# A change to a kernel

A Trainium2 kernel in raw Bass for eight cores. Each change is traced through the code before it is run; then its result is given, and at the end why.

## The inputs

The reference program's inputs, by name, type and shape, before any split over the cores:

~~~text
x: float32 [2, 1024, 256]
cond_1024: float32 [2, 256]
L0_cond_W: float32 [512, 512]
L0_cond_W_b: float32 [512]
L0_cond_U: float32 [512, 256]
L0_cond_U_b: float32 [256]
L0_attn_Wq: float32 [1024, 128]
L0_attn_Wk: float32 [256, 128]
L0_attn_Wv: float32 [256, 128]
L0_attn_Wo: float32 [256, 1024]
L0_attn_q_phase_angle: float32 [16]
L0_attn_alibi_log_slopes: float32 [16]
L0_cond2_W1: float32 [256, 256]
L0_cond2_b1: float32 [256]
L0_cond2_W2: float32 [256, 256]
L0_cond2_b2: float32 [256]
L0_ffn_Wg: float32 [8, 256]
L0_ffn_bg: float32 [8]
L0_ffn_W1: float32 [8, 64, 256]
L0_ffn_W2: float32 [8, 256, 64]
~~~

## The kernel

This version passes the check below. Parts that the changes do not touch are left out, as marked.

~~~python
from contextlib import ExitStack
import concourse.bass as bass
import numpy as np
from concourse import mybir
F32 = mybir.dt.float32
F16 = mybir.dt.float16
U32 = mybir.dt.uint32
I32 = mybir.dt.int32
ACT = mybir.ActivationFunctionType
ALU = mybir.AluOpType
AX = mybir.AxisListType
P = 128
B, T, D = 2, 1024, 256
CORES = 8
STRIPES = CORES // B
ROWS = T // STRIPES
KT = D // P
G3 = 3 * D
GT = G3 // P
WSCALE = 64.0
STEPS = 16
CHUNKS = T // STEPS
QUAD = 4
# ... lines 24 to 29 left out
HEADS, GROUPS, HD = 16, 4, 64
REP = HEADS // GROUPS
INNER = HEADS * HD
IC = INNER // P
NB = T // P
KEY_CHUNKS = P // STEPS
# ... lines 36 to 46 left out
EXPERTS, RANK = 8, 64
ER = EXPERTS * RANK
MT = ER // P
QB = ROWS // P
FFN_SCALE = 2.0
TOK, POS = 0, 1
# ... lines 53 to 57 left out
def build(nc, ins, out):
    with ExitStack() as ctx:
        def sb(name, shape, dt=F32):
            return ctx.enter_context(nc.sbuf_tensor(name, shape, dt))
        kept = Kept()
        kept.ident = sb("ident", [P, P])
        kept.ident16, kept.ident_less = sb("ident16", [P, P], F16), sb("ident_less", [P, P], F16)
        kept.big_ident, kept.ident_by_key = sb("big_ident", [P, P], F16), sb("ident_by_key", [P, P], F16)
        kept.hist_hi, kept.hist_lo = (sb(name, [P, KT, NB, STEPS, KEY_CHUNKS], F16) for name in ("hist_hi", "hist_lo"))
        kept.stripe_is = sb("stripe_is", [P, STRIPES])
        kept.x_rows = sb("x_rows", [P, KT, ROWS])
        kept.wq_hi, kept.wq_lo = sb("wq_hi", [P, INNER], F16), sb("wq_lo", [P, INNER], F16)
        kept.wkv_hi, kept.wkv_lo = sb("wkv_hi", [P, 2, GROUPS * HD], F16), sb("wkv_lo", [P, 2, GROUPS * HD], F16)
        kept.woT_hi, kept.woT_lo = sb("woT_hi", [P, IC, D], F16), sb("woT_lo", [P, IC, D], F16)
        kept.w1_hi, kept.w1_lo = sb("w1_hi", [P, KT, ER], F16), sb("w1_lo", [P, KT, ER], F16)
        kept.wg_hi, kept.wg_lo = sb("wg_hi", [P, KT, EXPERTS], F16), sb("wg_lo", [P, KT, EXPERTS], F16)
        kept.w2T_hi, kept.w2T_lo = sb("w2T_hi", [P, MT, D], F16), sb("w2T_lo", [P, MT, D], F16)
        kept.bg_wide = sb("bg_wide", [P, EXPERTS])
        kept.gate = sb("gate", [P, KT])
        kept.spread = sb("spread", [64, ER], F16)
        kept.expert_no = sb("expert_no", [P, EXPERTS])
        kept.mask_q = sb("mask_q", [P, P], F16)
        kept.mask_k = sb("mask_k", [P, QW], F16)
        kept.wo_raw, kept.w1_raw, kept.w2_raw = sb("wo_raw", [P, IC, D]), sb("w1_raw", [P, KT, ER]), sb("w2_raw", [P, MT, D])
        kept.wg_raw = sb("wg_raw", [P, KT, EXPERTS])
        kept.select = sb("select", [P, STRIPES, P], F16)
        kept.q_a = sb("q_a", [P, GROUPS, NB, REP, QW], F16)
        kept.k_a = sb("k_a", [P, GROUPS, T], F16)
        kept.v_hi, kept.v_lo = sb("v_hi", [P, NB, GROUPS, 2 * HD], F16), sb("v_lo", [P, NB, GROUPS, 2 * HD], F16)
# ... lines 87 to 93 left out
        def _(sp):
            recurrence.sync(sp)
            sp.sem_inc(loaded, 1)
# ... lines 97 to 117 left out
def gru_phase(nc, ctx, sems, ins, kept):
    def sb(name, shape, dt=F32):
        return ctx.enter_context(nc.sbuf_tensor(name, shape, dt))
    def sem(name):
        return sems.enter_context(nc.semaphore(name))
    w_hi, w_lo = sb("w_hi", [P, 2 * KT, G3], F16), sb("w_lo", [P, 2 * KT, G3], F16)
    bias = sb("bias", [P, GT])
    scaled_bias = sb("scaled_bias", [P, GT])
# ... lines 126 to 152 left out
    table_out = sb("table_out", [P, 1])
    beginning = ExitStack()
    def early_sb(name, shape, dt=F32):
        return beginning.enter_context(nc.sbuf_tensor(name, shape, dt))
# ... lines 157 to 185 left out
    banks = [ctx.enter_context(nc.psum_tensor(f"gru_bank{i}", [P, 512], F32)) for i in range(8)]
    r_bank, u_bank, c_bank, cand_bank, side_bank = banks[0:2], banks[2:4], banks[4:6], banks[6], banks[7]
# ... lines 188 to 218 left out
    off_set, off_r_set, off_rh_set, off_u_set, off_z_set, off_c_set, off_kept, off_seen = (sem(name) for name in (
        "off_set", "off_r_set", "off_rh_set", "off_u_set", "off_z_set", "off_c_set", "off_kept", "off_seen"))
    verdict = {name: sem(f"verdict_{name}") for name in ("pe", "act", "dve", "pool")}
    W_PARTS = (slice(0, 2 * D), slice(2 * D, G3))
# ... lines 223 to 227 left out
    W_PIECES = [(KT * n + k, slice(D * g, D * (g + 1))) for n in range(2) for g in range(G3 // D) for k in range(KT)]
# ... lines 229 to 237 left out
    early = [(wkv_raw[:, n, :], kept.wkv_hi[:, n, :]) for n in range(2)]
    for n in range(2):
        half, cols = slice(HEADS // 2 * n, HEADS // 2 * (n + 1)), slice(512 * n, 512 * (n + 1))
        early += [(wq_turned[:, half, :, :].rearrange("p h d x -> p (h d x)"), kept.wq_hi[:, cols])]
# ... lines 242 to 246 left out
    def in_blocks(state):
        return state.rearrange("p k (b j) -> p k b j", j=KEY_CHUNKS)
# ... lines 249 to 267 left out
    def uh_number(number, s):
        return with_state(number, s) - number
    off_bank = [cand_bank, side_bank]
    layer_bank, back_bank = r_bank[1], [cand_bank, side_bank, cand_bank, u_bank[1]]
    def off_at(n):
        return off_bank[n % 2][:, :].rearrange("p (s k j) -> p s k j", s=4, k=KT)[:, n // 2 % 4, :, :]
    def quad(a, n):
        return a[:, :, QUAD * n:QUAD * (n + 1), :]
    def four_sums(bank, n):
        return bank[n % 2][:, :].rearrange("p (k q j) -> p k q j", k=KT, q=QUAD)
# ... lines 278 to 288 stand in the diff
                    one_pass()
# ... lines 290 to 295 stand in the diff
        sp.dma_start(angle[:, :], ins["angle"].broadcast_to((P, HEADS))).then_inc(angle_in, 16)
        for c in range(2):
            sp.dma_start(xT[:, :, HALF_T * c:HALF_T * (c + 1)],
                         ins["xT"].rearrange("(k p) t -> p k t", p=P)[:, :, HALF_T * c:HALF_T * (c + 1)]).then_inc(x_in[c], 16)
        sp.dma_start(kept.ident16[:, :], ins["ident16"]).then_inc(ident16_in, 16)
        for c in range(2):
            sp.wait_ge(x_in[c], 16)
        for name, at, part_in in zip(("W", "U"), W_PARTS, w_in[1]):
            sp.dma_start(w_raw[:, KT:2 * KT, at], ins[name][KT * P:2 * KT * P, :].rearrange("(k p) n -> p k n", p=P)).then_inc(part_in, 16)
        sp.dma_start(kept.ident[:, :], ins["ident"]).then_inc(ident_in, 16)
# ... lines 306 to 308 left out
        sp.dma_start(kept.stripe_is[:, :], ins["stripe_is"].broadcast_to((P, STRIPES))).then_inc(stripe_in, 16)
# ... lines 310 to 332 left out
    def run_pool(pool):
# ... lines 334 to 348 left out
        G.tensor_scalar(scaled_bias[:, :], bias[:, :], WSCALE, None, ALU.mult).then_inc(bias_set, 1)
        step(G.memset(ones[:, :], 1.0))
        def x_high(c):
            pool.wait_ge(x_in[c], 16)
            at = slice(HALF_CHUNKS * c, HALF_CHUNKS * (c + 1))
# ... lines 354 to 360 left out
        def rotation(n):
            half = slice(HEADS // 2 * n, HEADS // 2 * (n + 1))
            raw, cos_w, sin_w = wq_raw[:, half, :, :], by_head(cos[:, half], HD // 2), by_head(sin[:, half], HD // 2)
            for x, first, second, op in ((0, cos_w, sin_w, ALU.subtract), (1, sin_w, cos_w, ALU.add)):
                beside_step(6 * n + 3 * x)
                step(G.tensor_tensor(even[:, :, :], raw[:, :, :, 0], first, ALU.mult))
# ... lines 367 to 370 left out
            pool.sem_inc(rotated, 1)
        def beside_step(i):
            pool.wait_ge(fine_uh_set, min(3 + i, uh_number(PASSES - 1, 0)))
        def position_rows(j):
            g, first = divmod(2 * j, REP)
            step(G.tensor_copy(kept.q_a[64:96, g, :, first:first + 2, :],
                               slope_rest[64:96, 2 * j:2 * j + 2].rearrange("p (a h b) -> p a h b", a=1, b=1).broadcast_to((32, NB, 2, QW))))
# ... lines 378 to 393 left out
        for n in range(3):
            step(G.tensor_scalar(part[:, n, :], part[:, n, :], kept.ident[64:67, 64 + n:65 + n], None, ALU.mult))
# ... lines 396 to 404 left out
        def history():
            for q in range(STEPS):
                pool.wait_ge(hist_hi_set, q + 1)
                G.tensor_tensor(kept.hist_lo[:, :, :, q, :], in_blocks(h32[q % 2][:, :, :]), kept.hist_hi[:, :, :, q, :], ALU.subtract).then_inc(hist_lo_set, 1)
            pool.sem_inc(hist_hi_set, -STEPS)
        def weight_low(i):
# ... lines 411 to 413 left out
            else:
                pool.wait_ge(part_hi_set, i // 2 + 2)
                heads, cols = slice(4 * (i - 2), 4 * (i - 1)), slice(256 * (i - 2), 256 * (i - 1))
# ... lines 417 to 431 left out
        def sizes():
# ... lines 433 to 435 left out
            for q in range(STEPS - 1):
                pool.wait_ge(off_kept, q + 1)
                step(G.tensor_tensor(in_blocks(off_sq[:, :, :]), kept.hist_lo[:, :, :, q, :], kept.hist_lo[:, :, :, q, :], ALU.mult))
                step(G.tensor_tensor(miss_sq[:, 1, :, :], miss_sq[:, 1, :, :], off_sq[:, :, :], ALU.add))
            pool.sem_inc(off_seen, 1)
# ... lines 441 to 443 left out
    def run_act(act):
        A = nc.scalar.activation
# ... lines 446 to 455 left out
        def rough(n):
            h, m = units[n]
            act.wait_ge(xp_sums, n + 1)
            A(unit_steps(xp_hi[:, m, :, :], h), unit_sums(banks[ROUGH_BANK[n]]), ACT.Identity, bias=scaled_bias[:, m:m + 1]).then_inc(xp_hi_act, 1)
        def full(i):
            h, m = units[i]
            act.wait_ge(xp_sums, len(units) + i + 1)
            A(unit_steps(xp_lo[:, m, :, :], h), unit_sums(off_bank[i % 2]), ACT.Identity, bias=scaled_bias[:, m:m + 1]).then_inc(xp_split, 1)
# ... lines 464 to 467 left out
        A(slope[64:67, :], slope[64:67, :], ACT.Exp).then_inc(slope_exp_set, 1)
# ... lines 469 to 480 left out
        def by_key(to, of):
            blocks = of.shape[1] // P
# ... lines 483 to 514 left out
        def keep(q):
            act.wait_ge(h32_set, q + 1)
            A(kept.hist_hi[:, :, :, q, :], in_blocks(h32[q % 2][:, :, :]), ACT.Copy).then_inc(hist_hi_set, 1)
        def fine_pass(number, beside=None):
# ... lines 519 to 531 left out
            for s in range(FINE):
# ... lines 533 to 554 left out
                elif fill(full_units(number, s), 1) and beside is not None and s:
                    next(beside, None)
            if precise:
                keep_path(FINE - 1)
                fill(len(units), 2)
                act.sem_inc(r_sum, -with_state(number, last))
                for counted_up in (u_sum, c_sum_set):
                    act.sem_inc(counted_up, -fine_number(number, last))
        def scale_up(m):
            act.wait_ge(rest_set, m + 1)
            first = QUAD * m + 1
            A(rest_up[:, :, first:first + QUAD, :], quad(rest, m), ACT.Copy, scale=UP).then_inc(rest_up_set, 1)
# ... lines 567 to 589 left out
        def linear_pass(number, beside):
            before = (STEPS + 1) * number
            for l in range(STEPS + 1):
# ... lines 593 to 595 left out
                if number and l:
                    A(kept.hist_lo[:, :, :, l - 1, :], in_blocks(off_at(l)), ACT.Copy, scale=1 / UP).then_inc(off_kept, 1)
                if number == 0 and l == QUAD:
                    scale_up(QUADS - 1)
                elif l < STEPS:
                    next(beside, None)
        def one_pass():
# ... lines 603 to 613 left out
            for counted_up in (r_sum, u_sum, c_sum_set):
                act.sem_inc(counted_up, -STEPS)
        act.wait_ge(ident16_in, 16)
        A(kept.ident_less[:, :], kept.ident16[:, :], ACT.Copy, scale=-1.0).then_inc(ident_less_set, 1)
        work = preparation()
        full_done = 0
        for number in range(PASSES):
            fine_pass(number, work if number < PASSES - 1 else None)
        evaluate()
        linear_pass(0, work)
# ... lines 624 to 630 stand in the diff
            k, at = W_PIECES[i]
            if k < KT:
                dve.wait_ge(w_hi_set, 2 * KT)
            else:
                dve.wait_ge(u_hi_set, 2 * KT)
            V.scalar_tensor_tensor(out=w_lo[:, k, at], in0=w_raw[:, k, at], scalar=WSCALE, in1=w_hi[:, k, at],
                                   op0=ALU.mult, op1=ALU.subtract).then_inc(w_split, 1)
        def x_by_step(c, k):
            return xT[:, k, HALF_T * c:HALF_T * (c + 1)].rearrange("p (j l) -> p l j", l=STEPS)
# ... lines 640 to 643 left out
        def x_low(c, k):
            dve.wait_ge(x_hi_set[c], k + 1)
            at = slice(HALF_CHUNKS * c, HALF_CHUNKS * (c + 1))
            V.tensor_tensor(xT_lo[:, k, :, at], x_by_step(c, k), xT_hi[:, k, :, at], ALU.subtract).then_inc(x_split, 1)
        def rough(n):
            h, m = units[n]
            dve.wait_ge(xp_sums, n + 1)
            V.tensor_scalar(unit_steps(xp_hi[:, m, :, :], h), unit_sums(banks[ROUGH_BANK[n]]), scaled_bias[:, m:m + 1], None, ALU.add).then_inc(xp_hi_dve, 1)
        V.memset(zeros[:, :], 0.0)
        V.memset(kept.v_hi[:, :, :, HD:2 * HD], 1.0).then_inc(warm_set, 1)
        V.memset(kept.v_lo[:, :, :, HD:2 * HD], 0.0)
# ... lines 655 to 754 left out
        def third_pass():
# ... lines 756 to 790 left out
            for counted_up in (r_set, u_set):
                dve.sem_inc(counted_up, -with_state(PASSES - 1, last))
            dve.sem_inc(c_set, -fine_number(PASSES - 1, last))
# ... lines 794 to 869 left out
        def compare_off():
            ratio = (SMALL / (AGREE * UP)) ** 2
            dve.wait_ge(off_kept, STEPS)
            V.tensor_tensor(miss[:, :, 0:CHUNKS - 1], off_at(STEPS)[:, :, 0:CHUNKS - 1], ahead_of[:, :, 0:CHUNKS - 1], ALU.subtract).then_inc(compared, 1)
            dve.wait_ge(compared, 1)
            dve.wait_ge(off_seen, 1)
# ... lines 876 to 881 left out
            dve.sem_inc(compared, -3)
# ... lines 883 to 916 left out
        def compare():
# ... lines 918 to 924 left out
            dve.sem_inc(compared, -3)
        def conclude():
            dve.wait_ge(verdict["dve"], 1)
            dve.sem_inc(verdict["dve"], -1)
            V.tensor_copy(unsettled[:, :], side_bank[0:1, 0:1]).then_inc(verdict["dve"], 1)
            dve.wait_ge(verdict["dve"], 1)
            for name in ("pe", "act", "pool"):
                dve.sem_inc(verdict[name], 1)
        def last_pass():
# ... lines 934 to 936 left out
            for counted_up in (hist_lo_set, r_set, u_set, c_set, h32_set, uh32_set, t32_set, rh32_set):
                dve.sem_inc(counted_up, -STEPS)
            conclude()
        def again():
# ... lines 941 to 944 left out
            dve.sem_inc(compared, -2)
            V.tensor_tensor(t_lo[:, :, :], start[:, :, :], t_hi[:, :, :], ALU.subtract).then_inc(t_lo_set, 1)
            dve.sem_inc(t_hi_set, 1)
# ... lines 948 to 965 left out
    def run_pe(pe):
        MM = nc.tensor.matmul
        def keep_warm(count, bank=banks[0]):
            for _ in range(count):
                MM(bank[0:HD, 0:GROUPS * HD], kept.v_hi[:, 0, 0, HD:2 * HD], kept.v_hi[:, 0, :, HD:2 * HD], start=True, stop=True)
# ... lines 971 to 976 left out
        def full_unit_parts():
            for i, (h, m) in enumerate(units):
                cols, bank = slice(P * m, P * (m + 1)), unit_sums(off_bank[i % 2])
# ... lines 980 to 1011 left out
        def products(bank, l, g, of, weights, fresh=False):
# ... lines 1013 to 1098 left out
        def one_pass():
# ... lines 1100 to 1123 left out
            for counted_up in (t_hi_set, t_lo_set, rh_hi_set, rh_lo_set):
                pe.sem_inc(counted_up, -STEPS)
            for counted_up in (uh_hi_set, uh_lo_set):
                pe.sem_inc(counted_up, 1 - STEPS)
# ... lines 1128 to 1133 left out
        def four_products(bank, n, g, of, weights):
            for w in weights:
                for k in range(KT):
                    for m in range(KT):
                        mm = MM(four_sums(bank, n)[:, m, :, :], w[:, KT + k, g * D + m * P:g * D + (m + 1) * P], of[:, k, :, :],
                                start=False, stop=True, skip_group_check=True)
            return mm
        def back(n):
            for k in range(KT):
                for ident, first in ((kept.ident16, QUAD * n), (kept.ident_less, QUAD * n + 1)):
                    mm = MM(four_back(n)[:, k, :, :], ident[:, :], path[:, k, first:first + QUAD, :], start=(k == 0 and ident is kept.ident16), stop=True, skip_group_check=True)
            return mm
        def evaluate():
# ... lines 1147 to 1149 left out
            for n in range(QUADS + 1):
# ... lines 1151 to 1176 left out
                elif n < QUADS - 1:
                    pe.wait_ge(xp_split, len(units))
                    back(n).then_inc(back_sum, 1)
        def rest_products(n):
            skip = int(n == 0)
            for k in range(KT):
                for m in range(KT):
                    yield MM(four_sums(r_bank, n)[:, m, skip:, :], w_hi[:, KT + k, R * D + m * P:R * D + (m + 1) * P],
                             rest_up[:, k, QUAD * n + skip:QUAD * (n + 1), :], start=(m == k == 0), stop=True, skip_group_check=True)
        def add_off(n, part):
            return MM(off_at(n), kept.ident16[:, :], part, start=False, stop=True, skip_group_check=True)
        def linear_pass(number):
# ... lines 1189 to 1192 left out
            keep_warm(10, r_bank[1])
# ... lines 1194 to 1197 left out
            MM(off_at(0), kept.ident16[:, :], start, start=True, stop=True, skip_group_check=True).then_inc(off_sum, 1)
            products(r_bank, 0, R, start, (w_hi,)).then_inc(off_r_sum, 1)
            for l in range(STEPS):
# ... lines 1201 to 1216 left out
                if number and l:
                    pe.wait_ge(off_kept, l)
                MM(off_at(n), kept.ident16[:, :], rest_up[:, :, n, :], start=(n // 2 % 4 == 0), stop=True, skip_group_check=True)
# ... lines 1220 to 1229 left out
        def layer(w, rhs):
            for m in range(KT):
                for k in range(KT):
                    mm = MM(layer_bank[:, m:m + 1], w[:, k, P * m:P * (m + 1)], rhs[:, k:k + 1],
                            start=(m == 0 and k == 0), stop=True, skip_group_check=True)
            mm.then_inc(layer_sums, 1)
        def check():
            pe.wait_ge(counted, 1)
            pe.sem_inc(counted, -1)
            MM(side_bank[0:1, 0:1], apart[:, :], ones[:, :], start=True, stop=True).then_inc(verdict["dve"], 1)
        def last_pass():
            one_pass()
            check()
        for number in range(PASSES):
            fine_pass(number)
        take(full_parts, FULL_PARTS * len(units))
# ... lines 1246 to 1255 stand in the diff
        return ctx.enter_context(nc.sbuf_tensor(name, shape, dt))
    def sem(name):
        return sems.enter_context(nc.semaphore(f"att_{name}"))
    ident, ident16, big_ident, ident_by_key = kept.ident, kept.ident16, kept.big_ident, kept.ident_by_key
    q_a, k_a, v_hi, v_lo = kept.q_a, kept.k_a, kept.v_hi, kept.v_lo
    q_b, k_b = sb("q_b", [P, GROUPS, NB, REP, QW], F16), sb("k_b", [P, GROUPS, T], F16)
    hist_hi, hist_lo = kept.hist_hi, kept.hist_lo
    mine_hi, mine_lo = sb("mine_hi", [P, ROWS], F16), sb("mine_lo", [P, ROWS], F16)
    peak = sb("peak", [P, 2, GROUPS, NB])
    peak_late = sb("peak_late", [P, GROUPS, NB // 2])
    peak16 = sb("peak16", [P, GROUPS, NB], F16)
# ... lines 1267 to 1269 left out
    table_out = sb("att_table_out", [P, 1])
    prob_sums = [sb(f"prob_sums{i}", [P, 2, P]) for i in range(2)]
    share = [sb(f"share{i}", [P, 2, P]) for i in range(2)]
    att = sb("att", [P, IC, ROWS])
    att_hi, att_lo = sb("att_hi", [P, IC, ROWS], F16), sb("att_lo", [P, IC, ROWS], F16)
    x1T, fT = sb("x1T", [P, KT, ROWS]), sb("fT", [P, KT, ROWS])
    f_hi, f_lo = sb("f_hi", [P, KT, ROWS], F16), sb("f_lo", [P, KT, ROWS], F16)
# ... lines 1277 to 1279 left out
    first, second, either, lead, weight = (sb(name, [P, QB, EXPERTS]) for name in ("first", "second", "either", "lead", "weight"))
    LOW_ROW = 32
    weight_split16 = sb("weight_split16", [P, QB, 64], F16)
    weightT = sb("weightT", [64, ROWS], F16)
    hidden, mixed = sb("hidden", [P, QB, MT, P]), sb("mixed", [P, QB, MT, P])
    mixed_hi, mixed_lo = sb("mixed_hi", [P, QB, MT, P], F16), sb("mixed_lo", [P, QB, MT, P], F16)
    outT = sb("outT_sb", [P, KT, ROWS])
    banks = [ctx.enter_context(nc.psum_tensor(f"att_bank{i}", [P, 512], F32)) for i in range(8)]
    s_bank, m_bank, o_bank = banks[0:2], banks[2:4], [banks[4:6], banks[6:8]]
    y_bank, out_bank, h_bank, w_bank, l_bank, turn_bank = m_bank, m_bank, s_bank, o_bank[1], o_bank[0][0], o_bank[0][1]
    mine_bank = m_bank[1]
    def by_tile(bank, tiles):
        return bank[:, 0:P * tiles].rearrange("p (m q) -> p m q", m=tiles)
    mine_sums, mine_set = sem("mine_sums"), sem("mine_set")
    late_split = sem("late_split")
    LATE_PARTS = 1 + IC + 2 * KT + MT
    side_sums, side_hi, side_lo, side_copied = sem("side_sums"), sem("side_hi"), sem("side_lo"), sem("side_copied")
# ... lines 1297 to 1300 left out
    att_set, att_hi_set, att_split, last_split = sem("att_set"), sem("att_hi_set"), sem("att_split"), sem("last_split")
# ... lines 1302 to 1307 left out
    HALF_NB = NB // 2
    tiles = [(g, half, kb) for g in range(GROUPS) for half in range(2) for kb in range(HALF_NB * (half + 1))]
    PER_GROUP = len(tiles) // GROUPS
    sides = [("k", 0, 0), ("q", 0, 0), ("k", 0, 1), ("v", 0, 0), ("v", 1, 0), ("q", 1, 0), ("v", 2, 0), ("v", 3, 0),
             ("k", 1, 0), ("k", 1, 1), ("q", 2, 0), ("q", 3, 0)]
    AHEAD = 4
    SIDE_AT = {0: 4, 2: 5, 4: 6, 5: 7, 7: 8, 8: 9, 10: 10, PER_GROUP + 8: 11}
    SIDE_AT_TILE = {j: t for t, j in SIDE_AT.items()}
    SIDE_BANK = [4, 5, 6, 7, 5, 6, 7, 6, 7, 6, 7, 4]
    PARTS = {"k": 2, "q": 2, "v": 1}
    parts_before = [sum(PARTS[kind] for kind, _, _ in sides[:j]) for j in range(len(sides) + 1)]
    copies_before = [sum(kind != "v" for kind, _, _ in sides[:j]) for j in range(len(sides) + 1)]
    def bank_before(j):
        return max((i for i in range(j) if SIDE_BANK[i] == SIDE_BANK[j]), default=None)
    def needs(g, half):
        return max([sides.index(("k", g // 2, c)) for c in range(half + 1)] + [sides.index(("q", g, 0))])
    maxima = [(g, qb, c) for g in range(GROUPS) for qb in range(NB) for c in range(qb // HALF_NB + 1)]
    PER_MAX = 3 * HALF_NB
    max_before = [PER_MAX * g + n for g in range(GROUPS) for n in (0, HALF_NB)] + [len(maxima)]
    beside = [[] for _ in tiles]
    before_tiles = [("max", i) for i in range(HALF_NB)] + [("row", 0)]
    for n, count in enumerate((3, 3, 2, 0, 1, 1, 2, 1, 1, 1, 1, 1, 1, 2) + (1,) * PER_GROUP * (GROUPS - 2)):
        done = HALF_NB + sum(op == "max" for ops in beside for op, _ in ops)
        beside[n] += [("max", i) for i in range(done, done + count)]
    beside[3] += [("row", 1)]
    for g in range(1, GROUPS):
        beside[PER_GROUP * (g - 1) + (9 if g == 1 else 8)].append(("row", 2 * g))
        beside[PER_GROUP * g + 2].append(("row", 2 * g + 1))
    turns = before_tiles + [op for ops in beside for op in ops]
    HALF_USED = [HALF_NB, PER_GROUP]
    def max_width(i):
        _, qb, c = maxima[i]
        return min(HALF_T, P * (qb + 1 - HALF_NB * c))
    def first_block(t):
        _, half, kb = tiles[t]
        return max(0, kb - HALF_NB * half)
    def tile_view(buffer, t):
        return buffer[:, 0:P * (HALF_NB - first_block(t))]
    def head_view(bank):
        return bank.rearrange("p (b h i) -> p h b i", b=HALF_NB, h=REP)
# ... lines 1348 to 1355 left out
    def run_pool(pool):
        G = nc.gpsimd
        def outputs_low(g, half):
            at = slice(P * half, P * (half + 1))
# ... lines 1360 to 1362 left out
        def low_parts():
            parts = [(kept.wg_raw, kept.wg_hi, kept.wg_lo, slice(0, KT), slice(0, EXPERTS))]
            parts += [(kept.wo_raw, kept.woT_hi, kept.woT_lo, slice(c, c + 1), slice(0, D)) for c in range(IC)]
# ... lines 1366 to 1384 left out
    def run_act(act):
        A = nc.scalar.activation
        A(table_out[:, :], ident[:, 0:1], ACT.Exp)
        def side_high(j):
            kind, n, c = sides[j]
            bank = banks[SIDE_BANK[j]]
            act.wait_ge(side_sums, j + 1)
# ... lines 1392 to 1394 left out
            else:
                for e in range(2):
                    rows = bank[HD * e:HD * (e + 1), :]
                    if kind == "k":
                        A(k_a[0:HD, 2 * n + e, HALF_T * c:HALF_T * (c + 1)], rows, ACT.Copy, scale=1 / WSCALE).then_inc(side_hi, 1)
# ... lines 1400 to 1407 left out
        def pack(g, half):
            act.wait_ge(probs_used, PER_GROUP * g + HALF_USED[half])
            if g:
                act.wait_ge(share_set, 2 * (2 * (g - 1) + half + 1))
            for b in range(2):
                A(prob_sums[half][HD * b:HD * (b + 1), :, :].rearrange("p e (c i) -> p e c i", i=QW),
                  head_view(o_bank[g % 2][half][HD:P, :])[:, 2 * b:2 * b + 2, :, :], ACT.Copy).then_inc(sums_packed, 1)
        def outputs_high(g, half):
            at = slice(P * half, P * (half + 1))
            act.wait_ge(att_set, 4 * (2 * g + half + 1))
# ... lines 1418 to 1421 left out
        for t in range(len(tiles)):
# ... lines 1423 to 1428 left out
            A(tile_view(probs_hi[r], t), tile, ACT.Exp, scale=SCORE_SCALE).then_inc(probs_set, 1)
# ... lines 1430 to 1456 left out
        A(weightT[0:LOW_ROW + EXPERTS, :], turn_bank[0:LOW_ROW + EXPERTS, 0:ROWS], ACT.Copy).then_inc(weightT_set, 1)
# ... lines 1458 to 1460 left out
    def run_dve(dve):
        V = nc.vector
        V.memset(weight_split16[:, :, :], 0.0)
        dve.wait_ge(mine_sums, 1)
        for h, mine in enumerate((mine_hi, mine_lo)):
            V.tensor_copy(mine[:, :], mine_bank[:, ROWS * h:ROWS * (h + 1)]).then_inc(mine_set, 1)
        def side_low(j):
            kind, n, c = sides[j]
            bank = banks[SIDE_BANK[j]]
            at = slice(HALF_T * c, HALF_T * (c + 1))
            for e in range(PARTS[kind]):
                dve.wait_ge(side_hi, parts_before[j] + e + 1)
# ... lines 1473 to 1480 left out
                V.scalar_tensor_tensor(out=to, in0=of, scalar=1 / WSCALE, in1=high, op0=ALU.mult, op1=ALU.subtract).then_inc(side_lo, 1)
            if kind == "k":
                V.tensor_copy(k_b[HD:P, 2 * n:2 * n + 2, at], k_a[0:HD, 2 * n:2 * n + 2, at]).then_inc(side_copied, 1)
            elif kind == "q":
                V.tensor_copy(q_b[0:HD, n, :, :, :], q_a[0:HD, n, :, :, :]).then_inc(side_copied, 1)
# ... lines 1486 to 1489 left out
        def peaks(i):
            g, half = divmod(i, 2)
            blocks = slice(HALF_NB * half, HALF_NB * (half + 1))
            dve.wait_ge(peak_done, max_before[i + 1])
            if half:
                V.tensor_tensor(peak_late[:, g, :], peak[:, 0, g, blocks], peak[:, 1, g, blocks], ALU.max).then_inc(peak_joined, 1)
                dve.wait_ge(peak_joined, g + 1)
            V.tensor_scalar(peak16[:, g, blocks], peak_late[:, g, :] if half else peak[:, 0, g, blocks], -1 / PEAK_SCALE, None, ALU.mult
# ... lines 1498 to 1504 left out
        def normalize(g, half, steps=range(4)):
            no, at = 2 * g + half, slice(P * half, P * (half + 1))
            for step in steps:
# ... lines 1508 to 1514 left out
                for b in range(2):
                    V.tensor_tensor(block_view(att[HD * e:HD * (e + 1), 2 * g + b, at]), head_view(o_bank[g % 2][half][0:HD, :])[:, 2 * b + e, :, :],
                                    block_view(share[half][HD * b:HD * (b + 1), e, :]), ALU.mult).then_inc(att_set, 1)
        side_low(0)
        take(before_tiles)
        for j in range(1, AHEAD):
            side_low(j)
        for t in range(len(tiles)):
            g, n = t // PER_GROUP, t % PER_GROUP
# ... lines 1524 to 1530 left out
        def outputs_low(half):
            c, at = 2 * GROUPS - 2, slice(P * half, P * (half + 1))
            dve.wait_ge(att_hi_set, c + half + 1)
            V.tensor_tensor(att_lo[:, c:c + 2, at], att[:, c:c + 2, at], att_hi[:, c:c + 2, at], ALU.subtract).then_inc(last_split, 1)
        def residual(q):
            at = slice(P * q, P * (q + 1))
# ... lines 1537 to 1542 left out
        def gated_low(q):
            at = slice(P * q, P * (q + 1))
# ... lines 1545 to 1547 left out
        normalize(GROUPS - 1, 1)
# ... lines 1549 to 1569 left out
        for q in range(QB):
            for n, to in enumerate((first, second)):
# ... lines 1572 to 1574 left out
        V.tensor_tensor(lead[:, :, :], first[:, :, :], second[:, :, :], ALU.subtract).then_inc(router, 1)
        V.tensor_tensor(either[:, :, :], first[:, :, :], second[:, :, :], ALU.add).then_inc(router, 1)
# ... lines 1577 to 1585 left out
                        ).then_inc(weight_split, 1)
        for q in range(QB):
            dve.wait_ge(h_set, q + 1)
            dve.wait_ge(weight_sums, q + 1)
            V.tensor_tensor(mixed[:, q, :, :], by_tile(w_bank[q], MT), hidden[:, q, :, :], ALU.mult).then_inc(mixed_set, 1)
        for q in range(QB):
            dve.wait_ge(mixed_hi_set, q + 1)
            V.tensor_tensor(mixed_lo[:, q, :, :], mixed[:, q, :, :], mixed_hi[:, q, :, :], ALU.subtract).then_inc(mixed_split, 1)
        for q in range(QB):
            at = slice(P * q, P * (q + 1))
# ... lines 1596 to 1628 stand in the diff
                pe.wait_ge(*((peak_done, i + 1) if kind == "max" else (row_set, i + 1)))
            return m_bank[turn_no % 2]
        def maximum(i):
            g, qb, c = maxima[i]
            if i % PER_MAX in (0, HALF_NB):
                pe.wait_ge(side_hi, parts_before[needs(g, qb // HALF_NB) + 1])
            dst, width = bank_of(turns.index(("max", i))), max_width(i)
            masked = c == qb // HALF_NB
            mm = MM(dst[:, 0:width], q_a[0:67, g, qb, :, :].rearrange("p h i -> p (h i)"), k_a[0:67, g, HALF_T * c:HALF_T * c + width],
                    start=True, stop=True, skip_group_check=True)
            if masked:
                mm = MM(dst[:, width - P:width], big_ident[:, :], kept.mask_q[:, :], start=False, stop=True, skip_group_check=True)
            mm.then_inc(peak_sums, 1)
        def row(i):
# ... lines 1643 to 1645 left out
            for b in range(HALF_NB):
                qb = HALF_NB * half + b
                mm = MM(dst[0:1, P * b:P * (b + 1)], peak16[:, g, qb:qb + 1], ident16[:, :],
                        start=b == 0, stop=True, skip_group_check=True)
            mm.then_inc(row_turned, 1)
        def score(t):
# ... lines 1652 to 1659 left out
            keys, queries = slice(P * kb, P * (kb + 1)), slice(HALF_NB * half + first_block(t), HALF_NB * (half + 1))
            masked = kb >= HALF_NB * half
            MM(dst, k_a[0:97, g, keys], q_a[0:97, g, queries, :, :].rearrange("p b h i -> p (b h i)"), start=True, stop=False)
            mm = MM(dst, k_b[:, g, keys], q_b[:, g, queries, :, :].rearrange("p b h i -> p (b h i)"), start=False, stop=True)
            if masked:
                mm = MM(dst[:, 0:P], ident_by_key[:, :], kept.mask_k[:, :].rearrange("p (a q) -> p a q", a=1).broadcast_to((P, REP, QW)),
                        start=False, stop=True, skip_group_check=True)
            mm.then_inc(scores, 1)
        def use(t):
            g, half, kb = tiles[t]
            r = t % RING
            if t % PER_GROUP == 0 and g >= 2:
                pe.wait_ge(att_set, 8 * (g - 1))
            if g == 0 and kb % 2 == 0:
                pe.wait_ge(side_lo, parts_before[sides.index(("v", max(kb // 2, half), 0)) + 1])
            if kb == 0 and g:
                pe.wait_ge(side_lo, parts_before[max(j for j, i in enumerate(SIDE_BANK) if i == 4 + 2 * (g % 2) + half and SIDE_AT_TILE.get(j, 0) <= t) + 1])
            pe.wait_ge(probs_split, t + 1)
            dst = o_bank[g % 2][half][:, P * first_block(t):]
            for i, (p, v) in enumerate(((probs_hi, v_hi), (probs_hi, v_lo), (probs_lo, v_hi))):
                mm = MM(dst, v[:, kb, g, :], tile_view(p[r], t), start=(kb == 0 and i == 0), stop=True, skip_group_check=True)
            mm.then_inc(probs_used, 1)
        def outputs(g, q):
            at = slice(P * q, P * (q + 1))
            pe.wait_ge(*((att_split, 2 * g + q + 1) if g < GROUPS - 1 else (last_split, q + 1)))
            for m in range(KT):
                for c in (2 * g, 2 * g + 1):
                    for i, (w, a) in enumerate(((kept.woT_hi, att_hi), (kept.woT_lo, att_hi), (kept.woT_hi, att_lo))):
                        mm = MM(by_tile(y_bank[q], KT)[:, m, :], w[:, c, P * m:P * (m + 1)], a[:, c, at],
                                start=(g == 0 and m == 0 and c == 0 and i == 0), stop=True, skip_group_check=True)
            if g == GROUPS - 1:
                mm.then_inc(y_sums, 1)
        def mixture(q):
            at = slice(P * q, P * (q + 1))
            pe.wait_ge(f_split, q + 1)
            for k in range(KT):
                for n, (f, w) in enumerate(((f_hi, kept.wg_hi), (f_hi, kept.wg_lo), (f_lo, kept.wg_hi))):
                    mm = MM(l_bank[:, EXPERTS * q:EXPERTS * (q + 1)], f[:, k, at], w[:, k, :], start=(q == 0 and k == 0 and n == 0), stop=True,
                            skip_group_check=True)
            if q == QB - 1:
                mm.then_inc(logit_sums, 1)
            for m in range(MT):
                for k in range(KT):
                    for n, (w, f) in enumerate(((kept.w1_hi, f_hi), (kept.w1_lo, f_hi), (kept.w1_hi, f_lo))):
                        mm = MM(by_tile(h_bank[q], MT)[:, m, :], w[:, k, P * m:P * (m + 1)], f[:, k, at],
                                start=(m == 0 and k == 0 and n == 0), stop=True, skip_group_check=True)
            mm.then_inc(h_sums, 1)
        def take(ops):
            for op, i in ops:
                (maximum if op == "max" else row)(i)
# ... lines 1710 to 1722 stand in the diff
        take(before_tiles[-1:])
        keep_warm(8)
        side(AHEAD)
        for t in range(len(tiles)):
            g, n = t // PER_GROUP, t % PER_GROUP
            score(t)
            take(beside[t])
            if SIDE_AT.get(t, AHEAD) > AHEAD:
                side(SIDE_AT[t])
# ... lines 1732 to 1736 left out
        for g in range(GROUPS):
            outputs(g, 0)
        for g in range(GROUPS):
# ... lines 1740 to 1742 left out
        keep_warm(12, y_bank[1])
        pe.wait_ge(weight_split, 1)
        for q in range(QB):
            mm = MM(turn_bank[0:LOW_ROW + EXPERTS, P * q:P * (q + 1)], weight_split16[:, q, 0:LOW_ROW + EXPERTS], ident16[:, :],
                    start=q == 0, stop=True, skip_group_check=True)
        mm.then_inc(weight_turned, 1)
        keep_warm(4, y_bank[1])
        pe.wait_ge(weightT_set, 1)
        for q in range(QB):
            for m in range(MT):
                mm = MM(by_tile(w_bank[q], MT)[:, m, :], kept.spread[0:LOW_ROW + EXPERTS, P * m:P * (m + 1)],
                        weightT[0:LOW_ROW + EXPERTS, P * q:P * (q + 1)], start=m == 0, stop=True, skip_group_check=True)
            mm.then_inc(weight_sums, 1)
        for q in range(QB):
            if q == 0:
                keep_warm(11, y_bank[1])
            products = ((kept.w2T_hi, mixed_hi), (kept.w2T_lo, mixed_hi), (kept.w2T_hi, mixed_lo))
            pe.wait_ge(mixed_hi_set, q + 1)
            for i, (w, mix) in enumerate(products):
                if mix is mixed_lo:
                    pe.wait_ge(mixed_split, q + 1)
                for k in range(KT):
                    for m in range(MT):
                        mm = MM(by_tile(out_bank[q], KT)[:, k, :], w[:, m, P * k:P * (k + 1)], mix[:, q, m, :],
                                start=(i == 0 and k == 0 and m == 0), stop=True, skip_group_check=True)
            mm.then_inc(out_sums, 1)
    return Programs(run_sync, run_pool, run_act, run_dve, run_pe)
_INS = {"xT": (D, T), "xT_rows": (D, ROWS), "cond": (P, KT), "W": (2 * D, 2 * D), "U": (2 * D, D), "gru_bias": (P, GT),
        "angle": (1, HEADS), "log_slope": (1, HEADS), "wqT": (P, INNER), "wkT": (P, GROUPS * HD),
        "wvT": (P, GROUPS * HD), "woT": (INNER, D), "c1T": (D, D), "c2T": (D, D), "c_bias": (P, 2 * KT), "wgT": (D, EXPERTS),
        "bg": (1, EXPERTS), "w1T": (D, ER), "w2T": (ER, D),
        "ident": (P, P), "expert_no": (1, EXPERTS), "stripe_is": (1, STRIPES)}
_INS16 = {"ident16": (P, P), "big_ident": (P, P), "key_rows": (P - HD, T), "mask_q": (P, P), "mask_k": (P, QW), "spread": (64, ER)}
def build_program(nc):
    ins = {name: nc.dram_tensor(f"in_{name}", shape, F32, kind="ExternalInput").ap() for name, shape in _INS.items()}
    ins |= {name: nc.dram_tensor(f"in_{name}", shape, F16, kind="ExternalInput").ap() for name, shape in _INS16.items()}
    out = nc.dram_tensor("outT", (D, ROWS), F32, kind="ExternalOutput").ap()
    build(nc, ins, out)
def constants():
    key_rows = np.zeros((P - HD, T), np.float16)
# ... lines 1783 to 1787 left out
    return {"ident": np.eye(P, dtype=np.float32), "ident16": np.eye(P, dtype=np.float16),
            "big_ident": (MASK_STEP * np.eye(P)).astype(np.float16), "key_rows": key_rows, "spread": spread,
            "expert_no": np.arange(EXPERTS, dtype=np.float32).reshape(1, EXPERTS)}
def stripe_constants(s):
    queries, keys = STRIPES * np.arange(QW) + s, np.arange(P)
    mask = np.where(keys[None, :] > queries[:, None], MASKED, 0.0).astype(np.float16)
    return {"mask_q": np.tile(mask, (REP, 1)), "mask_k": np.ascontiguousarray(mask.T),
            "stripe_is": (np.arange(STRIPES) == s).astype(np.float32).reshape(1, STRIPES)}
def kernel(**inputs):
# ... lines 1797 to 1813 left out
    for core in range(CORES):
        b, s = divmod(core, STRIPES)
        maps.append({**shared, "xT": lay(a["x"][b].T), "xT_rows": lay(a["x"][b, s::STRIPES].T),
# ... lines 1817 to 1819 left out
    for core in range(CORES):
        b, s = divmod(core, STRIPES)
        full[b, s::STRIPES] = result.results[core]["outT"].T
    return full
~~~

## The check

Each version is built for the chip and then run in the instruction-level simulator with its race detector on. The run must end, and the outputs must be finite and agree with the reference within bounds. A version can fail by a data race, a semaphore race, a deadlock, NaN or inf, wrong values, a read of memory that it has not written, or a refusal by the build. The simulator fills memory that was never written with NaN and refuses most reads of bytes that still belong to an earlier tile. The race detector takes semaphore waits and drains, with what follows from them, as order. Queue order serves between TensorE's matmuls and transposes, except in the row-tile case below; on another engine it does not order a compute instruction's write after an earlier compute instruction's read, whatever the distance. It also counts as data races, when nothing orders them, two engines on one PSUM bank and 32-partition quadrant, reads included; two matmuls from different row tiles of one tiling mode into one bank and quadrant; and two Pool instructions in which different Q7 cores both read or both write the same 16 partitions, the cores being counted from each operand's start partition. A wait on an engine's compute instruction covers its earlier compute instructions. Most reads of SBUF or PSUM bytes last written under another tensor's name are refused, padding included.

## Change 1, to the kernel above

~~~diff
--- before.py
+++ after.py
@@ -278,11 +278,13 @@
     def four_back(n):
         return back_bank[n][:, :].rearrange("p (k q j) -> p k q j", k=KT, q=QUAD)
     QUADS = STEPS // QUAD
-    def until_settled(engine, name, one_pass):
+    def until_settled(engine, name, one_pass, first=None, then=None):
         engine.wait_ge(verdict[name], 1)
         engine.sem_inc(verdict[name], -1)
         more = engine.value_load(unsettled[0:1, 0:1], min_val=0, max_val=P)
         with engine.If(more > 0):
+            if first is not None:
+                first(engine)
             with engine.Fori(0, 2 * CHUNKS):
                 again = engine.value_load(unsettled[0:1, 0:1], min_val=0, max_val=P)
                 with engine.If(again > 0):
@@ -290,6 +292,8 @@
                     engine.wait_ge(verdict[name], 1)
                     engine.sem_inc(verdict[name], -1)
                 engine.nop()
+            if then is not None:
+                then(engine)
             engine.nop()
     TABLES, REST, COND, LATE, KEYS = 16 * 2, 16 * 7, 16 * 2, 16 * 5, 16 * 3
     def run_sync(sp):
@@ -624,7 +628,10 @@
         linear_pass(1, work)
         for _ in work:
             pass
-        until_settled(act, "act", one_pass)
+        def exponentials(act):
+            A(table_out[:, :], scaled_bias[:, 0:1], ACT.Exp)
+        exponentials(act)
+        until_settled(act, "act", one_pass, None, exponentials)
     def run_dve(dve):
         V = nc.vector
         def weight_low(i):
@@ -1246,10 +1253,11 @@
         evaluate()
         linear_pass(0)
         linear_pass(1)
-        keep_warm(8)
+        pe.wait_ge(off_kept, STEPS)
+        pe.wait_ge(off_seen, 1)
+        kept.first_products(pe)
         check()
-        keep_warm(8)
-        until_settled(pe, "pe", last_pass)
+        until_settled(pe, "pe", last_pass, kept.forget_products, kept.first_products)
     return Programs(run_sync, run_pool, run_act, run_dve, run_pe)
 def attention_phase(nc, ctx, sems, out, kept):
     def sb(name, shape, dt=F32):
@@ -1596,33 +1604,48 @@
             dve.wait_ge(out_sums, q + 1)
             V.scalar_tensor_tensor(out=outT[:, :, at], in0=by_tile(out_bank[q], KT), scalar=1 / WSCALE, in1=x1T[:, :, at],
                                    op0=ALU.mult, op1=ALU.add).then_inc(out_set, 1)
+    def side_products(pe, j):
+        MM = nc.tensor.matmul
+        kind, n, c = sides[j]
+        bank = banks[SIDE_BANK[j]]
+        blocks = slice(HALF_NB * c, HALF_NB * (c + 1))
+        if j >= AHEAD:
+            pe.wait_ge(side_lo, parts_before[bank_before(j) + 1])
+            if SIDE_AT_TILE[j] >= PER_GROUP:
+                pe.wait_ge(att_set, 8)
+        if kind == "k":
+            cols = slice(P * n, P * (n + 1))
+            for i, (w, h) in enumerate(((kept.wkv_hi, hist_hi), (kept.wkv_lo, hist_hi), (kept.wkv_hi, hist_lo))):
+                mm = MM(bank[:, :], w[:, 0, cols], h[:, POS, blocks, :, :].rearrange("p b l j -> p (b l j)"), start=i == 0, stop=i == 2)
+        elif kind == "q":
+            pe.wait_ge(mine_set, 2)
+            for pair in range(2):
+                cols = slice(REP * HD * n + P * pair, REP * HD * n + P * (pair + 1))
+                for i, (w, h) in enumerate(((kept.wq_hi, mine_hi), (kept.wq_lo, mine_hi), (kept.wq_hi, mine_lo))):
+                    mm = MM(bank[:, :].rearrange("p (b a i) -> p a b i", a=2, b=NB)[:, pair, :, :], w[:, cols], h[:, :], start=(pair == 0 and i == 0), stop=True,
+                            skip_group_check=True)
+        else:
+            for a in range(2):
+                for i, (h, w) in enumerate(((hist_hi, kept.wkv_hi), (hist_hi, kept.wkv_lo), (hist_lo, kept.wkv_hi))):
+                    mm = MM(bank[:, GROUPS * HD * a:GROUPS * HD * (a + 1)], h[:, TOK, 2 * n + a, :, :].rearrange("p l j -> p (l j)"), w[:, 1, :], start=(a == 0 and i == 0), stop=True,
+                            skip_group_check=True)
+        mm.then_inc(side_sums, 1)
+    def first_products(pe):
+        for h, hist in enumerate((hist_hi, hist_lo)):
+            for s in range(STRIPES):
+                mm = nc.tensor.matmul(mine_bank[:, ROWS * h:ROWS * (h + 1)].rearrange("p (b j a) -> p b a j", b=NB, j=KEY_CHUNKS), kept.select[:, s, :],
+                                      hist[:, POS, :, s::STRIPES, :], start=(h == 0 and s == 0), stop=True,
+                                      skip_group_check=True)
+        mm.then_inc(mine_sums, 1)
+        side_products(pe, 0)
+    def forget_products(pe):
+        pe.sem_inc(mine_sums, -1)
+        pe.sem_inc(side_sums, -1)
+    kept.first_products, kept.forget_products = first_products, forget_products
     def run_pe(pe):
         MM, turn = nc.tensor.matmul, nc.tensor.transpose
         def side(j):
-            kind, n, c = sides[j]
-            bank = banks[SIDE_BANK[j]]
-            blocks = slice(HALF_NB * c, HALF_NB * (c + 1))
-            if j >= AHEAD:
-                pe.wait_ge(side_lo, parts_before[bank_before(j) + 1])
-                if SIDE_AT_TILE[j] >= PER_GROUP:
-                    pe.wait_ge(att_set, 8)
-            if kind == "k":
-                cols = slice(P * n, P * (n + 1))
-                for i, (w, h) in enumerate(((kept.wkv_hi, hist_hi), (kept.wkv_lo, hist_hi), (kept.wkv_hi, hist_lo))):
-                    mm = MM(bank[:, :], w[:, 0, cols], h[:, POS, blocks, :, :].rearrange("p b l j -> p (b l j)"), start=i == 0, stop=i == 2)
-            elif kind == "q":
-                pe.wait_ge(mine_set, 2)
-                for pair in range(2):
-                    cols = slice(REP * HD * n + P * pair, REP * HD * n + P * (pair + 1))
-                    for i, (w, h) in enumerate(((kept.wq_hi, mine_hi), (kept.wq_lo, mine_hi), (kept.wq_hi, mine_lo))):
-                        mm = MM(bank[:, :].rearrange("p (b a i) -> p a b i", a=2, b=NB)[:, pair, :, :], w[:, cols], h[:, :], start=(pair == 0 and i == 0), stop=True,
-                                skip_group_check=True)
-            else:
-                for a in range(2):
-                    for i, (h, w) in enumerate(((hist_hi, kept.wkv_hi), (hist_hi, kept.wkv_lo), (hist_lo, kept.wkv_hi))):
-                        mm = MM(bank[:, GROUPS * HD * a:GROUPS * HD * (a + 1)], h[:, TOK, 2 * n + a, :, :].rearrange("p l j -> p (l j)"), w[:, 1, :], start=(a == 0 and i == 0), stop=True,
-                                skip_group_check=True)
-            mm.then_inc(side_sums, 1)
+            side_products(pe, j)
         def bank_of(turn_no):
             if turn_no >= 2:
                 kind, i = turns[turn_no - 2]
@@ -1710,13 +1733,7 @@
         def keep_warm(count, bank=s_bank[1]):
             for _ in range(count):
                 MM(bank[0:HD, 0:GROUPS * HD], v_hi[:, 0, 0, HD:2 * HD], v_hi[:, 0, :, HD:2 * HD], start=True, stop=True)
-        for h, hist in enumerate((hist_hi, hist_lo)):
-            for s in range(STRIPES):
-                mm = MM(mine_bank[:, ROWS * h:ROWS * (h + 1)].rearrange("p (b j a) -> p b a j", b=NB, j=KEY_CHUNKS), kept.select[:, s, :],
-                        hist[:, POS, :, s::STRIPES, :], start=(h == 0 and s == 0), stop=True,
-                        skip_group_check=True)
-        mm.then_inc(mine_sums, 1)
-        for j in range(AHEAD):
+        for j in range(1, AHEAD):
             side(j)
         take(before_tiles[:-1])
         keep_warm(8)
~~~

### Trace

1. The diff, hunk by hunk.
- `until_settled` gains `first` and `then`, called inside `If(more > 0)` before and after the `Fori`.
- ACT gains `exponentials`: an Exp from `scaled_bias[:, 0:1]` to `table_out`, once before `until_settled` and once as `then`.
- The GRU `run_pe` loses two `keep_warm(8)`, gains waits on `off_kept` and `off_seen`, and calls `kept.first_products(pe)` before `check()`. `forget_products` and `first_products` become the two hooks.
- In attention, the body of `side` becomes `side_products(pe, j)`. `first_products` holds the `mine_bank` products and side 0, and `forget_products` subtracts 1 from `mine_sums` and `side_sums`.
- Attention's `run_pe` drops the mine loop and starts its sides at `range(1, AHEAD)`.

2. Names. `kept.first_products` is assigned when `attention_phase` runs and used when the GRU `run_pe` is emitted. `build` calls `recurrence.sync(sp)` from inside a block function, on a `Programs` object made earlier. Semaphores come from a stack `sems` separate from `ctx`, so those of both phases can be live together. The lines calling `attention_phase` (87 to 93) are left out, so the order is only suggested by this structure. `side_products` uses `sides`, `banks`, `mine_set`, `side_lo` and `att_set`, all in `attention_phase` scope. It defines its own `MM`.

3. Banks. `mine_bank = m_bank[1]` is attention bank 3. `SIDE_BANK[0]` is 4. If both sets of eight full banks cover PSUM in the same order, these are the GRU's `u_bank[1]` and `c_bank[0]`. Could ACT or DVE still be reading them when PE writes?
- PE first waits `off_kept` >= 16. ACT increments it for `l` = 1 to 16 of linear pass 1. The last one reads `off_at(16)`, with 16 % 2 = 0, so bank 6.
- That final value follows from the step-15 u and c sums through the `off_u_set`, `off_z_set` and `off_c_set` chain, so reads of banks 2 to 5 lie behind it.
- `back_bank[3]` is also bank 3. It feeds `rest`, which is consumed by `rest_up` before linear pass 1.
- DVE's printed `compare_off` reads `off_at(STEPS)`, bank 6. `layer_bank` is bank 1. `conclude` reads `side_bank`, bank 7.
No printed reader touches bank 3 or 4 beside the new products. Lines 876 to 881 and 883 to 916 are left out.

4. PSUM contents. The mine loop's first matmul has `start=True` (h=0, s=0) and clears the bank's bits. h=1 writes columns 256 to 511 with `start=False`, and by the Trainium skill's PSUM page a clear bit means overwrite, then s=1 to 3 add. Side 0 is kind "k" with `start=i == 0` on a whole 512-column bank. `check()` then writes only bank 7. Bits and names in banks 3 and 4 are therefore settled before the attention readers come.

5. Operands of the early products.
- `hist_lo[..., l-1, :]` is written by ACT for l = 1 to 16, and `off_kept` >= 16 covers all sixteen.
- `hist_hi` belongs to the state that the passes linearize around. Pool writes it for these products before `sizes()`, so `off_seen` >= 1 covers it; ACT writes it only in `keep`, inside `one_pass`.
- `kept.select`, `wkv_hi` and `wkv_lo` have writers in omitted lines. The `early` list puts `wkv_hi` first in the preparation. If Pool makes `select` or `wkv_lo` before `sizes()`, `off_seen` >= 1 covers them, since Pool raises it after its last awaited step.
The remaining exposure is ACT's `for _ in work: pass`, which runs after linear pass 1. Whether any of these operands falls there is not printed.

6. Can the two new waits hang, or race with a clear? `off_kept` reaches 16 from ACT without anything PE would issue later. Pool's `sizes` waits `off_kept` up to 15 and then raises `off_seen`. Neither needs `check()`. DVE waits on the same values, and no printed line subtracts from either semaphore. Both count up once, in linear pass 1 only. Lines 876 to 881 could hold a clear, but none is printed.

7. Settled path, `more` = 0. `first_products` sets `mine_sums` = 1 and `side_sums` = 1. `check` raises `verdict["dve"]`, DVE concludes and the engines leave. Attention's DVE waits `mine_sums` >= 1 and copies bank 3. ACT's `side_high(0)` waits `side_sums` >= 1. PE continues with sides 1 to 3, so `side_sums` reaches 4 as before. Side 1 is "q" and waits `mine_set` >= 2, raised by DVE's two copies, which depend on nothing later on PE. No cycle appears.

8. Unsettled path. PE has waited for `verdict["pe"]`, raised by DVE after the `check` matmul; MATMULs complete in order, so both increments have landed before the two `sem_inc(..., -1)`. Passes rewrite the GRU banks and the history. The early reads of `hist` finish before the verdict that releases ACT and Pool to rewrite it. `then` reissues the products after the last verdict wait, and DVE's concluding pass stands behind the new history. ACT and DVE cannot be waiting on the old count 1: they enter attention only after later verdicts, each of which needs PE's later checks. The semaphores return to 1 each. That path closes.

9. ACT's extra Exp. `scaled_bias` is written by Pool (`bias_set`), and ACT has read it as a bias in `rough` and `full`. A `[P, 1]` SBUF input and output is legal. The value is exp(64·bias), which overflows fp32 only for a bias near 1.39; the input range is not printed. Nothing printed reads `table_out`.
Could attention's reuse of the space race with this late read? `w_hi` and `w_lo` take 2·4·768·2 = 12288 bytes, so `scaled_bias` lies a little above 12288 in the phase. With the same base, `q_b` (8192) and `k_b` (8192 to 16384) cover it. The printed `k_b` write, the copy of `k_a`, follows `side_low`'s wait on `side_hi`, an ACT instruction later than the Exp. For `table_out` the offset cannot be formed. An unguarded early write is DVE's memset of `weight_split16`, 256 bytes wide, so an overlap would be a coincidence.

10. Removed blocks. The dropped `keep_warm` matmuls carried no semaphore. The moved mine loop had no wait of its own in the printed lines, and its ordering is now supplied by the two new waits. Sides 1 to 3 keep their waits.

11. Weighing. No fault follows from the printed lines. The riskiest new access is PE's early write of banks 3 and 4 and its read of `hist_lo`; `pe.wait_ge(off_kept, STEPS)` closes both. Least certain are the unseen writers of `select` and `wkv_lo`, with `off_seen` as the apparent guard; a miss there would be a data race. An overflow in the table-warming Exp is a smaller risk. The forecast is a pass.

Verdict before the run: it passes the check (chance of passing: 73 in 100).

### Result

The version produced NaN or inf.

~~~text
NonfiniteError: dt.float32@scaled_bias_set:[[6, 128], [1, 1]]_acted has 7 nonfinite elements, 5.46875%
~~~

## Trying a fix

Step 9 found it: `scaled_bias_set`, pitch 6 (`GT`), 128 partitions, is the Exp input. Seven of 128 results overflow (5.46875%). The repair must bound the exponent; `scale=1 / WSCALE` cancels the 64 inside `exponentials`, covering both calls and keeping an operand ACT already reads.

~~~diff
--- before.py
+++ after.py
@@ -630,5 +630,5 @@
             pass
         def exponentials(act):
-            A(table_out[:, :], scaled_bias[:, 0:1], ACT.Exp)
+            A(table_out[:, :], scaled_bias[:, 0:1], ACT.Exp, scale=1 / WSCALE)
         exponentials(act)
         until_settled(act, "act", one_pass, None, exponentials)
~~~

The exponent becomes the plain bias, finite in fp32 for any bias below about 88, and the helper serves both calls. No buffer, wait or count changes. The run stopped at the Exp, so the early products on PE, their unseen operand writers and the late access to `table_out` may still hide a second fault. The printed waits make a pass the likelier result. Chance of passing: 77 in 100.

The patched version passed the check.

The run confirms that one scale on the Exp clears the message, and the rest of the change passes with it; the patched version was not run on a chip. The patch cures the fault for the check and gives up no part of the change. No printed line reads `table_out`, so on the printed code it changes no output: it only makes finite a value to which the check objected. The result still depends on the data: a bias above about 88.7 would overflow again. The pass does not show whether the run took the unsettled path, so the second call of `exponentials` is not proven.

## Why change 1 failed

The rule is the stated check's: outputs must be finite, and a version fails by NaN or inf; the message names an activation's own result, here one that no printed line reads. Before the change no printed line put `scaled_bias` through an Exp. `rough` and `full` only add it under `ACT.Identity`, and attention's warming Exp reads `ident`, whose entries are 0 or 1. On the printed code a chip's outputs would not be harmed.

On a chip. Only the checker objects to this; by the code and the pages no harm to the result on a chip follows (not run).

The trace in hindsight. Step 9 had the overflow right and then moved on with "Nothing printed reads `table_out`", treating an unread result as harmless. The check lists NaN or inf as a failure in itself.

Its "only for a bias near 1.39" should read above about 1.386. The wording also makes an ordinary value sound remote: one of 128 entries is enough, and nothing printed limits `bias`.

Step 11 repeated the error by ranking the overflow below the unseen writers of `select` and `wkv_lo`, and its "No fault follows from the printed lines" set aside a risk that was already computed. The deciding counts in steps 3, 4, 6 and 7 hold, and the patched version keeps those early products and passes.

To carry over. When an added ACTIVATE only warms a table set, bound its input through the function: an Exp of data scaled by 64 overflows fp32 once the value before scaling is above about 1.386, and this check faults the infinite result even if nothing reads it.
